# A change to a kernel

A Trainium2 kernel in raw Bass. Each change is traced through the code before it is run; then its result is given, and at the end why.

## The inputs

From the reference program:

~~~python
kernel_name = 'mk_seq_postln_d2_jaxref_r8_e1a34d'
~~~

The reference program's inputs, by name, type and shape:

~~~text
L0_attn_x: float32 [2, 512, 256]
L0_attn_Wq: float32 [256, 256]
L0_attn_Wk: float32 [256, 256]
L0_attn_Wv: float32 [256, 256]
L0_attn_Wo: float32 [256, 256]
L0_ffn_SU_ug: float32 [256]
L0_ffn_SU_dp: float32 [1024]
L0_ffn_Wscale_ug: float32 [2048]
L0_ffn_Wscale_dp: float32 [256]
L0_ffn_W_up: float32 [1024, 256]
L0_ffn_W_gate: float32 [1024, 256]
L0_ffn_W_down: float32 [256, 1024]
L1_attn_w_qkv: float32 [3072, 256]
L1_attn_w_out: float32 [256, 2048]
L1_attn_q_norm_w: float32 [64]
L1_attn_k_norm_w: float32 [64]
L1_ffn_w_gate: float32 [1024, 256]
L1_ffn_w_up: float32 [1024, 256]
L1_ffn_w_down: float32 [256, 1024]
~~~

## The kernel

This version passes the check below. Parts that the changes do not touch are left out, as marked.

~~~python
from contextlib import ExitStack
import numpy as np
import concourse.bass as bass
from concourse import mybir
ALU = mybir.AluOpType
ACT = mybir.ActivationFunctionType
AX = mybir.AxisListType
F32 = mybir.dt.float32
F32R = mybir.dt.float32r
BF16 = mybir.dt.bfloat16
P = 128
B, T, C = 2, 512, 256
KB = C // P
TT = T // P
LN_EPS = 1e-5
H0, HD0 = 16, 16
HG = 4
NHG = H0 // HG
# ... lines 19 to 21 left out
PART_BLOCKS = [[0], [1], [2, 3]]
PART_AT = [(W0_AT[kbs[0]], sum(T - kb * P for kb in kbs)) for kbs in PART_BLOCKS]
INTER = 1024
NI = INTER // P
KV, REP, HD1 = 8, 4, 64
WIN = 64
NQ = T // WIN
GW = (REP + 1) * HD1
GV = GW + HD1
GN = GW + HD1
# ... lines 32 to 46 left out
EARLY_AT = [NI + 5, NI + 6, NI + 7]
EARLY = len(EARLY_AT)
SLOTS = 3
FLAG = 2
# ... lines 51 to 58 stand in the diff
          + [("qkv", g, "split", "pool") for g in range(KV)]
          + [("wout", i, "split", "pool") for i in range(WOUT_FIRST)]
          + [ch + ("split", "pool") for i in range(len(FFN1_CHUNKS))
# ... lines 62 to 113 stand in the diff
            s.append(("xt", 1, 1))
        if 4 <= n < 4 + KV:
            s.append(("chunk", ("qkv", n - 4)))
        if n == NI + 1:
            s.append(("ln", 1, 0))
        if n == NI + 3:
            s.append(("xt", 2, 0))
        if n in EARLY_AT:
# ... lines 122 to 136 left out
    for n in range(2, B * NI + 2):
        s.append(("ffn", 1, n))
        if n == 2:
            s.append(("xt", 3, 1))
        if n == NI + 1:
# ... lines 142 to 148 stand in the diff
            return ctx.enter_context(nc.semaphore(name))
        def place(scope, name, shape, dt=F32):
            return scope.enter_context(nc.sbuf_tensor(name, [P] + shape, dt))
        def keep(name, shape, dt=F32):
            return place(ctx, name, shape, dt)
        xh = keep("x_t_high", [B, KB, T], F32R)
        xl = keep("x_t_low", [B, KB, T], F32R)
        with ExitStack() as s:
            place(s, "below_work", [TT * C], F32)
            dtmp = place(s, "down_scaled", [2, 512], F32)
        with ExitStack() as s:
            place(s, "below_pair", [TT * C], F32)
            pair = place(s, "ug0_sum_difference", [1024], F32)
        xn = keep("x_rows", [B * TT, C])
        raw = keep("raw_chunks", [SLOTS, 1024])
        ident = keep("identity", [P])
        had = keep("hadamard", [P], F32R)
        eye2 = keep("eye_twice", [P], BF16)
        wmask = keep("window_mask", [2, 512], BF16)
        sign_ug = keep("sign_ug", [KB])
        sign_dp = keep("sign_dp", [NI])
# ... lines 170 to 175 stand in the diff
        var_eps = keep("ln_var_eps", [TT])
        rstd = keep("ln_rstd", [TT])
        rs0 = keep("row_sums0", [TT, HG])
# ... lines 179 to 185 left out
        with ExitStack() as s:
            place(s, "below_tree", [4096], F32)
            tree = place(s, "down_tree", [2, NI, C], F32)
        with ExitStack() as s:
# ... lines 190 to 194 left out
            ktl = place(s, "k_t_low", [2, T], F32R)
            pr = place(s, "probs", [4, 4, P], F32)
            end_b = nc.sbuf_base
# ... lines 198 to 204 stand in the diff
            qkvl = place(s, "qkv_low", [KV, KB * GV], F32R)
            end_b = nc.sbuf_base
        with ExitStack() as s:
# ... lines 208 to 212 left out
        hold_b = keep("place_b", [(max(end_a, end_b, end_c) - nc.sbuf_base + 3) // 4])
        base_c = nc.sbuf_base
        with ExitStack() as s:
# ... lines 216 to 232 stand in the diff
            v1 = place(s, "v1_rows", [5, 2, TT, HD1], F32)
            rot1 = place(s, "rope_cos_part", [TT, GW], F32)
            ssq = place(s, "square_sums", [TT * (REP + 1)], F32)
# ... lines 236 to 256 left out
        for layer, at in ((0, ffn0_at), (1, ffn1_at)):
# ... lines 258 to 263 left out
        full = [sem(f"bank{i}_full") for i in range(8)]
        emptied_ = [sem(f"bank{i}_emptied") for i in range(8)]
        ch_in = [sem(f"chunk_in{i}") for i in range(SLOTS)]
# ... lines 267 to 273 stand in the diff
        tree_in = sem("tree_in")
        tables_in = sem("tables_in")
        stored = sem("rows_stored")
# ... lines 277 to 285 left out
        hi_done = sem("high_of_bank")
# ... lines 287 to 289 left out
        dn_lo = sem("down0_low_done")
# ... lines 291 to 301 left out
        def chunk_wait(eng, key):
            k = CHUNK_NO[key]
            kind, low = CHUNKS[k][2:]
            if kind != "copy":
                eng.wait_ge(ch_hi, counted(k, lambda c: c[2] != "copy"))
            eng.wait_ge(ch_lo[low], counted(k, lambda c: c[3] == low))
        def emptied(eng, *keys):
            for key in keys:
                bank, n = job[key]
                eng.wait_ge(emptied_[bank], n + 1)
        after_out = {}
        unmarked = []
        hi_no = {}
        block = ctx.enter_context(nc.Block())
        @block.tensor
        def _(pe):
            def claim(key, bank=None):
                if bank is None:
                    bank = ring_at[0] % RING
                    ring_at[0] += 1
                job[key] = (bank, fills[bank])
                if fills[bank]:
                    pe.wait_ge(emptied_[bank], fills[bank])
                fills[bank] += 1
                for out in unmarked:
                    after_out[out] = key
                unmarked.clear()
                return ps[:, bank, :], full[bank]
            def three(o, a, b_, first, last, **kw):
                (ah_, al_), (bh_, bl_) = a, b_
                nc.tensor.matmul(o, ah_, bh_, start=first, stop=False, **kw)
                nc.tensor.matmul(o, ah_, bl_, start=False, stop=False, **kw)
                return nc.tensor.matmul(o, al_, bh_, start=False, stop=last, **kw)
            acc = {}
            def x_ready(layer, b):
                if layer == 0:
# ... lines 338 to 354 stand in the diff
                    o, done = claim(("v0", b, half_))
                    for t2 in range(2):
                        t = 2 * half_ + t2
                        for kb in range(KB):
                            mm = three(o[:, t2 * C:(t2 + 1) * C],
# ... lines 360 to 389 stand in the diff
                    acc["pv0"] = claim(("pv0", b, hg), 6)
                    emptied(pe, ("v0", b, 0), ("v0", b, 1))
                    pe.wait_ge(vaug_set, 1)
                o, done = acc["pv0"]
                for kb in (2 * half_, 2 * half_ + 1):
# ... lines 395 to 401 stand in the diff
                    mm.then_inc(done, 1)
            def turn0(b, hg):
                emptied(pe, ("pv0", b, hg))
                pe.wait_ge(const_in["identity"], 16)
                o, done = claim(("turn0", b, hg), 7)
                for t in range(TT):
                    mm = nc.tensor.transpose(o[:, t * P:(t + 1) * P], osb[:, t * P:(t + 1) * P], ident[:])
                mm.then_inc(done, 1)
            def at0(b):
                emptied(pe, *[("turn0", b, hg) for hg in range(NHG)])
                for kb in range(KB):
                    o, done = claim(("at0", b, kb))
                    for t in range(TT):
                        mm = nc.tensor.transpose(o[:, t * P:(t + 1) * P], an[:, t, kb * P:(kb + 1) * P], ident[:])
                    mm.then_inc(done, 1)
            def wo0(b):
                emptied(pe, *[("at0", b, kb) for kb in range(KB)])
                for half_ in range(2):
                    o, done = claim(("y", 0, b, half_))
                    for t2 in range(2):
                        t = 2 * half_ + t2
                        for kb in range(KB):
                            mm = three(o[:, t2 * C:(t2 + 1) * C],
                                       (ath[:, kb, t * P:(t + 1) * P], atl[:, kb, t * P:(t + 1) * P]),
                                       (w0h[:, 1, kb, C:2 * C], w0l[:, 1, kb, C:2 * C]), kb == 0, kb == KB - 1)
                    mm.then_inc(done, 1)
            def xt(layer, b):
                pe.wait_ge(xn_done, (layer - 1) * B + b + 1)
                for kb in range(KB):
                    o, done = claim(("xt", layer, b, kb))
                    for t in range(TT):
                        mm = nc.tensor.transpose(o[:, t * P:(t + 1) * P], xn[:, b * TT + t, kb * P:(kb + 1) * P],
                                                 ident[:])
                    mm.then_inc(done, 1)
            def prep_ug(c):
                chunk_wait(pe, ("ug0", c))
                for m in range(KB):
                    o, done = claim(("prep_ug", c, m))
                    nc.tensor.matmul(o, had[:], ph[:, m * 512:(m + 1) * 512], start=True, stop=False)
                    nc.tensor.matmul(o, had[:], pl[:, m * 512:(m + 1) * 512], start=False, stop=True).then_inc(done, 1)
# ... lines 442 to 510 left out
            def scores1(k, half_):
# ... lines 512 to 519 left out
                for q4 in range(4):
# ... lines 521 to 523 left out
                    for z, (qt, kt) in enumerate(((qth, kth), (qth, ktl), (qtl, kth))):
                        for h2 in range(2):
# ... lines 526 to 529 left out
                            if q4 == 3 and z == 2:
                                mm.then_inc(done, 1)
            def turn_p(k, c):
# ... lines 533 to 536 left out
                mm.then_inc(done, 1)
            def pv1(k, half_):
# ... lines 539 to 542 left out
                for q4 in range(4):
                    for h2 in range(2):
                        cols = slice(q4 * P, (q4 + 1) * P)
                        mm = nc.tensor.matmul(o[64 * h2:64 * h2 + 64, cols],
                                              v1[:, k % 5, 1 - q4 % 2, 2 * half_ + q4 // 2, :],
                                              prt[:, 2 * half_ + h2, cols], start=True, stop=True)
                mm.then_inc(done, 1)
            acc1 = {}
            def out1(k, half_):
# ... lines 552 to 554 left out
                if half_ == 0:
                    chunk_wait(pe, ("wout", k))
                emptied(pe, ("pv1", k, half_))
                o, done = acc1[half_]
                for t2 in range(2):
                    t = 2 * half_ + t2
                    for hp in range(2):
                        mm = three(o[:, t2 * C:(t2 + 1) * C],
# ... lines 563 to 566 left out
                if g == KV - 1:
                    mm.then_inc(done, 1)
                unmarked.append((k, half_))
            in_pass = dict(proj1=proj1, turn1k=turn1k, turn1q=turn1q, scores1=scores1, turn_p=turn_p, pv1=pv1, out1=out1)
            def attn1(k):
# ... lines 572 to 580 stand in the diff
            bank, n = job[key]
            eng.wait_ge(full[bank], n + 1)
            return ps[:, bank, :], emptied_[bank]
        def filled(eng, key):
            bank, n = job[key]
            eng.wait_ge(full[bank], n + 1)
# ... lines 587 to 605 left out
        def _(sp):
            def load_chunk(n):
                k = LOADS[n]
                name, c = CHUNKS[k][:2]
                if n >= SLOTS:
                    chunk_wait(sp, CHUNKS[LOADS[n - SLOTS]][:2])
                sp.dma_start(raw[:, n % SLOTS, 0:CHUNK_COLS[name]],
                             dram[name][:, c % KV if name == "wout" else c, :]).then_inc(ch_in[n % SLOTS], 16)
            def load_const(tile, name):
# ... lines 615 to 620 stand in the diff
            for tile, name in ((ident, "identity"), (scale_dp, "scale_dp"), (sign_dp, "sign_dp"),
                               (scale_ug, "scale_ug"), (sign_ug, "sign_ug")):
                load_const(tile, name)
            load_chunk(SLOTS + 1)
            sp.dma_start(xn[:, 0:TT, :], dram["x_rows"][:, 0:TT, :]).then_inc(rows_in[0], 16)
            for n in range(SLOTS + 2, len(LOADS)):
                if CHUNKS[LOADS[n]][0] == "msk":
                    chunk_wait(sp, ("ug0", 3))
                    sp.dma_start(xn[:, TT:, :], dram["x_rows"][:, TT:, :]).then_inc(rows_in[1], 16)
                    filled(sp, ("y", 0, B - 1, 1))
                    sp.dma_start(ctab[:], dram["cos_sin"]).then_inc(tables_in, 16)
                    sp.dma_start(nw[:], dram["norm_w"]).then_inc(tables_in, 16)
                load_chunk(n)
            for b in range(B):
                sp.wait_ge(xn_done, 3 * B + b + 1)
                sp.dma_start(out[:, b * TT:(b + 1) * TT, :], xn[:, b * TT:(b + 1) * TT, :]).then_inc(stored, 16)
            sp.wait_ge(stored, 16 * B)
        @block.scalar
        def _(act):
            def high(key, dst, **scale):
                o, _ = take(act, key)
                hi_no[key] = len(hi_no) + 1
                if scale:
                    nc.scalar.activation(dst, o, ACT.Copy, **scale).then_inc(hi_done, 1)
                else:
                    nc.scalar.copy(dst, o).then_inc(hi_done, 1)
            def chunk(key):
                k = CHUNK_NO[key]
                name, c, kind, low = CHUNKS[k]
# ... lines 650 to 653 left out
                elif kind == "pair":
                    act.wait_ge(pair_done, c + 1)
                    src = pair[:]
                else:
# ... lines 658 to 677 stand in the diff
                for h4 in (0, 2):
                    o, done = take(act, ("scores0", b, hg, part, h4))
                    nc.scalar.activation(wt[:, hg % 2, h4, at:at + w], o[:, 0:w], ACT.Relu,
                                         bias=bias0[:]).then_inc(done, 1)
            def pv0(b, hg, half_):
# ... lines 683 to 688 left out
                nc.scalar.copy(osb[:], o).then_inc(done, 1)
            def at0(b):
                for kb in range(KB):
                    high(("at0", b, kb), ath[:, kb, :])
            def xt(layer, b):
                for kb in range(KB):
                    high(("xt", layer, b, kb), xh[:, b, kb, :])
            def prep_ug(c):
                act.wait_ge(const_in["sign_ug"], 16)
                for m in range(KB):
                    high(("prep_ug", c, m), ug0h[:, c, m * 512:(m + 1) * 512], scale=sign_ug[:, m:m + 1])
            def prep_down(c):
                for m in range(2):
                    emptied(act, ("prep_down", c, m))
                    nc.scalar.copy(dn0h[:, c, m * 512:(m + 1) * 512], dtmp[:, m, :]).then_inc(dn_hi, 1)
            def ffn(layer, n):
# ... lines 705 to 716 left out
                nc.scalar.copy(hh[:, n % 3, :], hf[:, n % 2, :]).then_inc(hh_done, 1)
            def proj1(k, t):
                rows_free(act, k)
                o, done = take(act, ("proj1", k, t))
                nc.scalar.copy(qraw[:, k % 2, t, :], o[:, 0:GV]).then_inc(done, 1)
# ... lines 722 to 729 left out
            def turn1q(k, hp):
                o, _ = take(act, ("turn1q", k, hp))
                hi_no["turn1q", k, hp] = len(hi_no) + 1
                nc.scalar.copy(qth[:, k % 2, :, hp, :], o.rearrange("p (qb w) -> p qb w", qb=NQ)).then_inc(hi_done, 1)
# ... lines 734 to 740 left out
            def turn_p(k, c):
                o, done = take(act, ("turn1p", k, c))
                nc.scalar.copy(prt[:, c, :], o).then_inc(done, 1)
            def pv1(k, half_):
                o, _ = take(act, ("pv1", k, half_))
                hi_no[("pv1", k, half_)] = len(hi_no) + 1
                nc.scalar.copy(ah[:, :, half_ * 256:(half_ + 1) * 256].rearrange("p hp (q w) -> p q hp w", q=4),
                               o.rearrange("p (q hp w) -> p q hp w", q=4, hp=2)).then_inc(hi_done, 1)
# ... lines 749 to 753 left out
            in_pass = dict(proj1=proj1, turn1k=turn1k, turn1q=turn1q, turn_p=turn_p, pv1=pv1, squares=squares,
                            exps=exps, wout=wout)
            def attn1(k):
# ... lines 757 to 765 stand in the diff
        def _(dve):
            links = [0]
            def link(ins):
# ... lines 769 to 771 left out
            def low(key, dst, hi, o=None):
                o_, done = take(dve, key)
                dve.wait_ge(hi_done, hi_no[key])
                nc.vector.tensor_tensor(dst, o_ if o is None else o(o_), hi.bitcast(F32), ALU.subtract).then_inc(
                    done, 1)
            def chunk(key):
# ... lines 778 to 787 left out
                else:
                    r = raw_chunk(dve, k)
                if kind != "copy":
# ... lines 791 to 798 stand in the diff
                    last = nc.vector.tensor_copy(eye2[:], r)
# ... lines 800 to 813 stand in the diff
                    o, done = take(dve, ("scores0", b, hg, part, h4))
                    nc.vector.tensor_scalar(wt[:, hg % 2, h4, at:at + w], o[:, 0:w], -ATTN_THRESHOLD, 0.0,
                                            ALU.add, ALU.max).then_inc(done, 1)
            def turn0(b, hg):
                o, done = take(dve, ("turn0", b, hg))
                ov = o.rearrange("p (t h w) -> p t h w", t=TT, h=HG)
# ... lines 820 to 826 stand in the diff
                for kb in range(KB):
                    low(("at0", b, kb), atl[:, kb, :], ath[:, kb, :])
            def xt(layer, b):
                for kb in range(KB):
                    low(("xt", layer, b, kb), xl[:, b, kb, :], xh[:, b, kb, :])
            def ln(layer, b):
                if layer == 0:
                    dve.wait_ge(rows_in[b], 16)
                for half_ in range(2):
                    o, done = take(dve, ("y", layer, b, half_))
                    at = b * TT + 2 * half_
                    nc.vector.tensor_tensor(xn[:, at:at + 2, :], o.rearrange("p (t c) -> p t c", t=2),
                                            xn[:, at:at + 2, :], ALU.add).then_inc(done, 1)
# ... lines 840 to 842 left out
                    for t in (2 * half_, 2 * half_ + 1):
                        last = nc.vector.bn_aggr(mv[:, t, :], stats[:, t, :])
                last.then_inc(ln_var, 1)
                dve.wait_ge(ln_var, layer * B + b + 1)
                dve.wait_ge(ln_rstd, layer * B + b + 1)
                for t in range(TT):
                    at = b * TT + t
                    last = nc.vector.tensor_scalar(xn[:, at, :], xn[:, at, :], mv[:, t, 0:1], rstd[:, t:t + 1],
                                                   ALU.subtract, ALU.mult)
                last.then_inc(xn_done, 1)
            def prep_ug(c):
                dve.wait_ge(const_in["sign_ug"], 16)
                for m in range(KB):
                    key = ("prep_ug", c, m)
                    o, done = take(dve, key)
                    dve.wait_ge(hi_done, hi_no[key])
                    cols = slice(m * 512, (m + 1) * 512)
                    nc.vector.scalar_tensor_tensor(out=ug0l[:, c, cols], in0=o, scalar=sign_ug[:, m:m + 1],
                                                   in1=ug0h[:, c, cols].bitcast(F32), op0=ALU.mult,
                                                   op1=ALU.subtract).then_inc(done, 1)
            def prep_down(c):
                dve.wait_ge(const_in["sign_dp"], 16)
# ... lines 865 to 931 left out
            def normed(k):
# ... lines 933 to 945 left out
                nc.vector.tensor_tensor(
                    qn[:, :, 0:REP * HD1].rearrange("p t (h d) -> p t h d", d=HD1),
                    rot1[:, :, 0:REP * HD1].rearrange("p t (h d) -> p t h d", d=HD1),
                    inverse[:, :, 0:REP, :].to_broadcast([P, TT, REP, HD1]), ALU.mult).then_inc(qn_done, 1)
# ... lines 950 to 954 left out
            def probs(k, c):
                emptied(dve, ("scores1", k, c))
                link(nc.vector.reciprocal(pinv[:, c, :], psum1[:, c, :]))
                nc.vector.tensor_tensor(pr[:, c], pr[:, c],
                                        pinv[:, c, :].rearrange("p (q a) -> p q a", a=1).to_broadcast([P, 4, P]),
                                        ALU.mult).then_inc(pr_done[c], 1)
# ... lines 961 to 969 left out
            in_pass = dict(turn1k=turn1k, turn1q=turn1q, pv1=pv1, maxima=maxima, probs=probs, cosines=cosines,
                           square_sums=square_sums, normed=normed, values1=values1, rope_sums=rope_sums)
            def attn1(k):
# ... lines 973 to 979 stand in the diff
            dve.wait_ge(vaug_zero, 1)
            nc.vector.memset(vaug[:, :, :, HD0:HD0 + 1], 1.0).then_inc(vaug_set, 1)
            def tree_step():
                for name in ("scale_ug", "scale_dp"):
                    dve.wait_ge(const_in[name], 16)
# ... lines 985 to 992 stand in the diff
        def _(pool):
            links = [0]
            def link(ins):
# ... lines 996 to 998 left out
            def tree_step():
                pool.wait_ge(tree_in, 16)
                for n, st in enumerate((4, 2, 1)):
# ... lines 1002 to 1004 left out
                    last = nc.gpsimd.tensor_tensor(o[:, :, 1, :], a[:, :, 0, :], a[:, :, 1, :], ALU.subtract)
                    if st > 1:
                        link(last)
                last.then_inc(tree_done, 1)
            def pair_step(c):
                if c:
                    chunk_wait(pool, ("ug0", c - 1))
                else:
                    pool.wait_ge(dn_lo, 4)
                r = raw_chunk(pool, CHUNK_NO["ug0", c])
                nc.gpsimd.tensor_tensor(pair[:, 0:512], r[:, 0:512], r[:, 512:1024], ALU.add)
                nc.gpsimd.tensor_tensor(pair[:, 512:1024], r[:, 0:512], r[:, 512:1024], ALU.subtract).then_inc(
                    pair_done, 1)
            def chunk(key):
                k = CHUNK_NO[key]
# ... lines 1020 to 1024 left out
                pool.wait_ge(ch_hi, counted(k, lambda x: x[2] != "copy"))
                nc.gpsimd.tensor_tensor(dst, r, hi.bitcast(F32), ALU.subtract).then_inc(ch_lo["pool"], 1)
            def scores0(b, hg, part):
# ... lines 1028 to 1032 left out
            def prep_down(c):
                for m in range(2):
                    cols = slice(m * 512, (m + 1) * 512)
                    pool.wait_ge(dn_hi, 2 * c + m + 1)
                    nc.gpsimd.tensor_tensor(dn0l[:, c, cols], dtmp[:, m, :], dn0h[:, c, cols].bitcast(F32),
                                            ALU.subtract).then_inc(dn_lo, 1)
            def ln(layer, b):
                pool.wait_ge(ln_var, layer * B + b + 1)
                link(nc.gpsimd.tensor_scalar(var_eps[:], mv[:, :, 1], LN_EPS, None, ALU.add))
                nc.gpsimd.tensor_tensor(rstd[:], var_eps[:], half[:, 0:TT], ALU.pow).then_inc(ln_rstd, 1)
            def sines(k):
# ... lines 1044 to 1050 left out
                sv = sin5[:].rearrange("p t (h z d) -> p t h z d", h=REP + 1, z=2)
                ov = rot2[:].rearrange("p t (h z d) -> p t h z d", h=REP + 1, z=2)
                for z in range(2):
                    last = nc.gpsimd.tensor_tensor(ov[:, :, :, z, :], rv[:, :, :, 1 - z, :], sv[:, :, :, z, :], ALU.mult)
                last.then_inc(sin_done, 1)
# ... lines 1056 to 1065 left out
            def attn1(k):
                for step, behind, *part in GPSIMD_PASS:
                    if has(k - behind):
                        in_pass[step](k - behind, *part)
# ... lines 1070 to 1090 stand in the diff
    first = np.where(near & (j >= WIN), 0.0, MASKED).astype(f)
    msk = np.zeros((P, 1, 1024), f)
    msk[:, 0] = np.tile(np.concatenate([first] + [plain] * 7, axis=1), (2, 1))
    eye = np.zeros((P, 1, P), f)
    eye[:, 0] = np.tile(np.eye(WIN, dtype=f), (2, 2))
    inv = (f(1.0) / f(10000.0) ** (np.arange(0, HD1, 2, dtype=f) / f(HD1))).astype(f)
    ang = np.arange(T, dtype=f)[:, None] * inv[None, :]
    emb = np.concatenate([ang, ang], axis=-1)
    sign = np.where(np.arange(HD1) < HD1 // 2, f(-1.0), f(1.0))
    tab = np.stack([np.cos(emb), np.sin(emb) * sign])
# ... lines 1101 to 1107 stand in the diff
    }
def kernel(L0_attn_x, L0_attn_Wq, L0_attn_Wk, L0_attn_Wv, L0_attn_Wo, L0_ffn_SU_ug, L0_ffn_SU_dp, L0_ffn_Wscale_ug,
           L0_ffn_Wscale_dp, L0_ffn_W_up, L0_ffn_W_gate, L0_ffn_W_down, L1_attn_w_qkv, L1_attn_w_out,
# ... lines 1111 to 1126 left out
    w0 = np.stack([np.concatenate([k_rows(L0_attn_Wq), k_rows(L0_attn_Wk)], axis=2),
# ... lines 1128 to 1150 left out
    feed, dram = {}, {}
# ... lines 1152 to 1154 left out
        dram[name] = nc.dram_tensor("in_" + name, v.shape, mybir.dt.from_np(v.dtype), kind="ExternalInput").ap()
# ... lines 1156 to 1159 left out
~~~

## The check

Each version is built for the chip and then run in the instruction-level simulator with its race detector on. The run must end, and the outputs must be finite and agree with the reference within bounds. A version can fail by a data race, a semaphore race, a deadlock, NaN or inf, wrong values, a read of memory that it has not written, or a refusal by the build. The simulator fills memory that was never written with NaN and refuses most reads of bytes that still belong to an earlier tile. The race detector takes semaphore waits and drains, with what follows from them, as order. Queue order serves between TensorE's matmuls and transposes, except in the row-tile case below; on another engine it does not order a compute instruction's write after an earlier compute instruction's read, whatever the distance. It also counts as data races, when nothing orders them, two engines on one PSUM bank and 32-partition quadrant, reads included; two matmuls from different row tiles of one tiling mode into one bank and quadrant; and two Pool instructions in which different Q7 cores both read or both write the same 16 partitions, the cores being counted from each operand's start partition. A wait on an engine's compute instruction covers its earlier compute instructions. Most reads of SBUF or PSUM bytes last written under another tensor's name are refused, padding included.

## Change 1, to the kernel above

~~~diff
--- before.py
+++ after.py
@@ -51,8 +51,7 @@
 RING = 6
 FFN1_CHUNKS = [("ug1", c) for c in range(4)] + [("down1", c) for c in range(2)]
 WOUT_FIRST = NIT + 1 - next(step[1] for step in SCALAR_PASS if step[0] == "wout")
-CHUNKS = ([("x", 0, "split", "dve"), ("w0", 0, "split", "dve"), ("sel", 0, "copy", "dve"),
-           ("sel", 1, "copy", "dve"), ("w0", 1, "split", "dve"), ("x", 1, "split", "dve"),
+CHUNKS = ([("x", 0, "split", "dve"), ("w0", 0, "split", "dve"), ("w0", 1, "split", "dve"), ("x", 1, "split", "dve"),
            ("had", 0, "copy", "dve"), ("down0", 0, "tree", "dve"), ("down0", 1, "tree", "dve")]
           + [("ug0", c, "pair", "dve") for c in range(4)]
           + [("msk", 0, "copy", "dve"), ("eye", 0, "copy", "dve")]
@@ -62,52 +61,37 @@
              for ch in [FFN1_CHUNKS[i]] + [("wout", WOUT_FIRST + i)] * (WOUT_FIRST + i < NIT)])
 LOADS = [k for k, ch in enumerate(CHUNKS) if ch[2] != "tree"]
 CHUNK_NO = {(name, c): k for k, (name, c, _, _) in enumerate(CHUNKS)}
-CHUNK_COLS = {"x": 1024, "w0": 1024, "sel": 1024, "had": P, "down0": 1024, "ug0": 1024, "msk": 1024, "eye": P,
+CHUNK_COLS = {"x": 1024, "w0": 1024, "had": P, "down0": 1024, "ug0": 1024, "msk": 1024, "eye": P,
               "qkv": KB * GV, "wout": 512, "ug1": 1024, "down1": 1024}
 def counted(k, wanted):
     return sum(1 for ch in CHUNKS[:k + 1] if wanted(ch))
 def has(i):
     return 0 <= i < NIT
-def program_steps():
-    s = [("chunk", ("x", 0)), ("chunk", ("w0", 0)), ("chunk", ("sel", 0)), ("chunk", ("sel", 1)), ("qk0", 0),
-         ("chunk", ("w0", 1)), ("stack0", 0, 0), ("v0", 0), ("tree",), ("chunk", ("x", 1)), ("chunk", ("had", 0))]
-    for n in range(B * NHG + 1):
-        now, last, then = divmod(n, NHG), divmod(n - 1, NHG), divmod(n + 1, NHG)
-        if n == 1:
-            s.append(("chunk", ("down0", 0)))
-        if 2 <= n <= 5:
-            s.append(("pair", n - 2))
-        for part in range(3):
-            if n < B * NHG:
-                s.append(("scores0",) + now + (part,))
-            if n and part < 2:
-                s.append(("pv0",) + last + (part,))
-            if n == 1 and part == 0:
-                s.append(("prep_down", 0))
-        if n == 1:
-            s.append(("chunk", ("down0", 1)))
-        if 2 <= n <= 5:
-            s.append(("chunk", ("ug0", n - 2)))
-        if n + 1 < B * NHG:
-            if n + 1 == NHG:
-                s.append(("qk0", 1))
-            s.append(("stack0",) + then)
-        if n == 1:
-            s.append(("prep_down", 1))
-        if 2 <= n <= 5:
-            s.append(("prep_ug", n - 2))
-        if n == NHG:
-            s.append(("v0", 1))
-        if n == NHG + 1:
-            s.append(("at0", 0))
-        if n:
-            s.append(("turn0",) + last)
-        if n == B * NHG - 1:
-            s += [("wo0", 0), ("ln", 0, 0)]
-        if n == B * NHG:
-            s.append(("xt", 1, 0))
-    s += [("at0", 1), ("ffn", 0, 0), ("wo0", 1), ("ln", 0, 1), ("ffn", 0, 1), ("chunk", ("msk", 0)),
-          ("chunk", ("eye", 0)), ("rope_tables",)]
+WHEN = {("chunk", "x", 0): -9.0, ("chunk", "w0", 0): -8.0, ("qk0", 0, 0): -7.0, ("qk0", 0, 1): -6.0,
+        ("chunk", "w0", 1): -5.0, ("v0", 0): -4.0, ("scales",): -3.9, ("tree",): -3.8, ("chunk", "x", 1): -3.7,
+        ("chunk", "had", 0): -3.6, ("chunk", "down0", 0): 0.50, ("prep_down", 0): 0.75, ("chunk", "down0", 1): 1.45,
+        ("prep_down", 1): 1.80, ("qk0", 1, 0): 2.35, ("qk0", 1, 1): 2.85, ("v0", 1): 3.55, ("at0", 0): 5.35,
+        ("wo0", 0): 7.00, ("ln", 0, 0): 7.01, ("xt", 1, 0): 8.90}
+PER_UNIT = {("scores0", 0): 0.0, ("scores0", 1): 0.20, ("scores0", 2): 0.40, ("pv0", 0): 1.10, ("pv0", 1): 1.30,
+            ("turn0",): 1.92}
+PER_CHUNK = {("pair", "ug0"): 1.95, ("chunk", "ug0"): 2.45, ("prep_ug", "ug0"): 2.85}
+SHIFTED = {"tensor": {}, "scalar": {}, "vector": {}, "gpsimd": {}}
+def attn0_steps(engine):
+    shift = SHIFTED[engine]
+    timed = []
+    for key, at in WHEN.items():
+        timed.append((at + shift.get(key, 0.0), len(timed), (key[0], key[1:]) if key[0] == "chunk" else key))
+    for key, at in PER_UNIT.items():
+        for n in range(B * NHG):
+            timed.append((n + at + shift.get(key, 0.0), len(timed), key[:1] + divmod(n, NHG) + key[1:]))
+    for key, at in PER_CHUNK.items():
+        for c in range(4):
+            timed.append((c + at + shift.get(key, 0.0), len(timed),
+                          ("chunk", ("ug0", c)) if key[0] == "chunk" else (key[0], c)))
+    return [step for _, _, step in sorted(timed)]
+def later_steps():
+    s = [("at0", 1), ("ffn", 0, 0), ("wo0", 1), ("ln", 0, 1), ("ffn", 0, 1), ("chunk", ("msk", 0)),
+         ("chunk", ("eye", 0)), ("rope_tables",)]
     for n in range(2, B * NI + 2):
         s.append(("ffn", 0, n))
         if n == 3:
@@ -142,7 +126,7 @@
             s.append(("ln", 3, 0))
     s.append(("ln", 3, 1))
     return s
-STEPS = program_steps()
+LATER = later_steps()
 def post_ln_two_layers(nc, dram, out):
     with ExitStack() as ctx:
         def sem(name):
@@ -170,6 +154,7 @@
         scale_ug = keep("scale_ug", [2 * NI])
         scale_dp = keep("scale_dp", [C])
         bias0 = keep("bias_threshold", [1])
+        parity = keep("head_parity", [2])
         half = keep("minus_half", [REP * (REP + 1)])
         stats = keep("ln_stats", [TT, 6])
         mv = keep("ln_mean_var", [TT, 2])
@@ -198,7 +183,6 @@
         hold_a = keep("place_a", [(max(end_a, end_b) - nc.sbuf_base + 3) // 4])
         with ExitStack() as s:
             wt = place(s, "weights_t", [2, HG, W0_COLS], F32)
-            sel = place(s, "selectors", [2, 1024], F32R)
             end_a = nc.sbuf_base
         with ExitStack() as s:
             qkvh = place(s, "qkv_high", [KV, KB * GV], F32R)
@@ -216,17 +200,15 @@
             w0h = place(s, "w0_high", [2, KB, 512], F32R)
             w0l = place(s, "w0_low", [2, KB, 512], F32R)
             w0_end = nc.sbuf_base
-            qkh = place(s, "qk0_high", [2, KB, T], F32R)
-            qkl = place(s, "qk0_low", [2, KB, T], F32R)
-            stk = place(s, "qk0_stacks", [2, 2, 2, T], F32R)
+            q0h = place(s, "q0_high", [KB, T], F32R)
+            q0l = place(s, "q0_low", [KB, T], F32R)
+            k0h = place(s, "k0_high", [KB, 2, T], F32R)
+            k0l = place(s, "k0_low", [KB, 2, T], F32R)
             vaug = place(s, "v0_and_ones", [TT, H0, 32], F32)
             osb = place(s, "out0_t", [T], F32)
             an = place(s, "out0_rows", [TT, C], F32)
-            prep_at = (nc.sbuf_base - base_c) // 4
             ath = place(s, "out0_t_high", [KB, T], F32R)
             atl = place(s, "out0_t_low", [KB, T], F32R)
-        with ExitStack() as s:
-            place(s, "below_prep", [prep_at], F32)
             ph = place(s, "prep_high", [1024], F32R)
             pl = place(s, "prep_low", [1024], F32R)
         with ExitStack() as s:
@@ -267,7 +249,7 @@
         ch_hi = sem("chunk_high")
         ch_lo = {"dve": sem("chunk_low_dve"), "pool": sem("chunk_low_pool")}
         const_in = {name: sem("in_" + name) for name in
-                    ("identity", "sign_ug", "sign_dp", "scale_ug", "scale_dp")}
+                    ("identity", "parity", "sign_ug", "sign_dp", "scale_ug", "scale_dp")}
         scales_set = sem("scales_set")
         pair_done = sem("ug0_pair_done")
         rows_in = [sem(f"x_rows_in{b}") for b in range(B)]
@@ -338,17 +320,16 @@
                     chunk_wait(pe, ("x", b))
                 else:
                     emptied(pe, *[("xt", layer, b, kb) for kb in range(KB)])
-            def qk0(b):
+            def qk0(b, m):
                 x_ready(0, b)
                 chunk_wait(pe, ("w0", 0))
-                for z in range(2):
-                    for m in range(KB):
-                        o, done = claim(("qk0", b, z, m))
-                        for kb in range(KB):
-                            at = z * C + m * P
-                            mm = three(o, (w0h[:, 0, kb, at:at + P], w0l[:, 0, kb, at:at + P]),
-                                       (xh[:, b, kb, :], xl[:, b, kb, :]), kb == 0, kb == KB - 1)
-                        mm.then_inc(done, 1)
+                for z in (1, 0):
+                    o, done = claim(("qk0", b, z, m))
+                    for kb in range(KB):
+                        at = z * C + m * P
+                        mm = three(o, (w0h[:, 0, kb, at:at + P], w0l[:, 0, kb, at:at + P]),
+                                   (xh[:, b, kb, :], xl[:, b, kb, :]), kb == 0, kb == KB - 1)
+                    mm.then_inc(done, 1)
             def v0(b):
                 chunk_wait(pe, ("w0", 1))
                 for half_ in range(2):
@@ -360,30 +341,23 @@
                                        (xh[:, b, kb, t * P:(t + 1) * P], xl[:, b, kb, t * P:(t + 1) * P]),
                                        (w0h[:, 1, kb, 0:C], w0l[:, 1, kb, 0:C]), kb == 0, kb == KB - 1)
                     mm.then_inc(done, 1)
-            def stack0(b, hg):
-                chunk_wait(pe, ("sel", 1))
-                for z in range(2):
-                    emptied(pe, ("qk0", b, z, hg // 2))
-                    for j2 in range(2):
-                        j = (2 * hg + j2) % 4
-                        o, done = claim(("stack0", b, hg, z, j2))
-                        sv = sel[:].rearrange("p z (j l m) -> p z j l m", j=4, l=2)
-                        nc.tensor.matmul(o, sv[:, z, j, 0, :], qkh[:, z, hg // 2, :], start=True, stop=False)
-                        nc.tensor.matmul(o, sv[:, z, j, 1, :], qkl[:, z, hg // 2, :], start=False,
-                                         stop=True).then_inc(done, 1)
             def scores0(b, hg, part):
+                m, odd = divmod(hg, 2)
                 if part == 0:
-                    emptied(pe, *[("stack0", b, hg, z, j2) for z in range(2) for j2 in range(2)])
-                for h4 in range(HG):
-                    o, done = claim(("scores0", b, hg, part, h4))
-                    r = slice(64 * (h4 % 2), 64 * (h4 % 2) + 64)
-                    at = 0
-                    for kb in PART_BLOCKS[part]:
-                        w = T - kb * P
-                        mm = nc.tensor.matmul(o[:, at:at + w], stk[r, hg % 2, 1, h4 // 2, kb * P:(kb + 1) * P],
-                                              stk[r, hg % 2, 0, h4 // 2, kb * P:T], start=True, stop=True)
-                        at += w
-                    mm.then_inc(done, 1)
+                    emptied(pe, ("qk0", b, 0, m), ("qk0", b, 1, m))
+                heads = [claim(("scores0", b, hg, part, h4)) for h4 in range(HG)]
+                at = 0
+                for kb in PART_BLOCKS[part]:
+                    w = T - kb * P
+                    keys = slice(kb * P, (kb + 1) * P)
+                    for z, (kt, qt) in enumerate(((k0h, q0h), (k0l, q0h), (k0h, q0l))):
+                        for h4 in range(HG):
+                            r = slice(32 * h4, 32 * h4 + 32)
+                            mm = nc.tensor.matmul(heads[h4][0][:, at:at + w], kt[r, m, odd, keys], qt[r, m, kb * P:T],
+                                                  start=z == 0, stop=z == 2)
+                            if kb == PART_BLOCKS[part][-1] and z == 2:
+                                mm.then_inc(heads[h4][1], 1)
+                    at += w
             def pv0(b, hg, half_):
                 n = b * NHG + hg
                 if half_ == 0:
@@ -395,7 +369,7 @@
                     pe.wait_ge(w_mask, TT * n + kb + 1)
                     for h4 in range(HG):
                         w = T - kb * P
-                        mm = nc.tensor.matmul(o[32 * h4:32 * h4 + 32, kb * P:T], vaug[:, kb, HG * hg + h4, :],
+                        mm = nc.tensor.matmul(o[32 * h4:32 * h4 + 32, kb * P:T], vaug[:, kb, 8 * (hg // 2) + 2 * h4 + hg % 2, :],
                                               wt[:, hg % 2, h4, W0_AT[kb]:W0_AT[kb] + w],
                                               start=kb == 0, stop=kb == TT - 1, skip_group_check=True)
                 if half_:
@@ -572,9 +546,9 @@
                 for step, behind, *part in TENSOR_PASS:
                     if has(k - behind):
                         in_pass[step](k - behind, *part)
-            do = dict(qk0=qk0, v0=v0, stack0=stack0, scores0=scores0, pv0=pv0, turn0=turn0, at0=at0, wo0=wo0, xt=xt,
+            do = dict(qk0=qk0, v0=v0, scores0=scores0, pv0=pv0, turn0=turn0, at0=at0, wo0=wo0, xt=xt,
                       prep_ug=prep_ug, prep_down=prep_down, ffn=ffn, attn1=attn1)
-            for step, *args in STEPS:
+            for step, *args in attn0_steps("tensor") + LATER:
                 if step in do:
                     do[step](*args)
         def take(eng, key):
@@ -615,6 +589,7 @@
                 sp.dma_start(tile[:], dram[name]).then_inc(const_in[name], 16)
             for n in range(SLOTS):
                 load_chunk(n)
+            load_const(parity, "parity")
             sp.dma_start(tree[:, 0].rearrange("p a b -> p (a b)"),
                          dram["down0"].rearrange("p c n -> p (c n)")).then_inc(tree_in, 16)
             load_chunk(SLOTS)
@@ -658,20 +633,22 @@
                     act.wait_ge(tree_done, 1)
                     src = tree[:, 1, 4 * c:4 * c + 4, :].rearrange("p a b -> p (a b)")
                 nc.scalar.copy(chunk_target(name, c)[0], src).then_inc(ch_hi, 1)
-            def qk0(b):
-                for z in range(2):
-                    for m in range(KB):
-                        high(("qk0", b, z, m), qkh[:, z, m, :])
+            def qk0(b, m):
+                act.wait_ge(const_in["parity"], 16)
+                if b:
+                    filled(act, ("scores0", b - 1, 2 * m + 1, 2, HG - 1))
+                o, _ = take(act, ("qk0", b, 1, m))
+                for odd in range(2):
+                    last = nc.scalar.activation(k0h[:, m, odd, :], o, ACT.Copy, scale=parity[:, odd:odd + 1])
+                hi_no["qk0", b, 1, m] = len(hi_no) + 1
+                last.then_inc(hi_done, 1)
+                high(("qk0", b, 0, m), q0h[:, m, :], scale=float(HD0) ** -0.5)
             def v0(b):
                 act.wait_ge(vaug_zero, 1)
                 for half_ in range(2):
                     o, done = take(act, ("v0", b, half_))
                     nc.scalar.copy(vaug[:, 2 * half_:2 * half_ + 2, :, 0:HD0],
                                    o.rearrange("p (t h d) -> p t h d", t=2, h=H0)).then_inc(done, 1)
-            def stack0(b, hg):
-                for j2 in range(2):
-                    o, done = take(act, ("stack0", b, hg, 0, j2))
-                    nc.scalar.copy(stk[:, hg % 2, 0, j2, :], o).then_inc(done, 1)
             def scores0(b, hg, part):
                 act.wait_ge(bias_set, 1)
                 at, w = PART_AT[part]
@@ -757,9 +734,9 @@
                 for step, behind, *part in SCALAR_PASS:
                     if has(k - behind):
                         in_pass[step](k - behind, *part)
-            do = dict(chunk=chunk, qk0=qk0, v0=v0, stack0=stack0, scores0=scores0, pv0=pv0, at0=at0, xt=xt,
+            do = dict(chunk=chunk, qk0=qk0, v0=v0, scores0=scores0, pv0=pv0, at0=at0, xt=xt,
                       prep_ug=prep_ug, prep_down=prep_down, ffn=ffn, attn1=attn1)
-            for step, *args in STEPS:
+            for step, *args in attn0_steps("scalar") + LATER:
                 if step in do:
                     do[step](*args)
         @block.vector
@@ -791,8 +768,6 @@
                     dve.wait_ge(ch_hi, counted(k, lambda x: x[2] != "copy"))
                     hi, dst = chunk_target(name, c)
                     last = nc.vector.tensor_tensor(dst, r, hi.bitcast(F32), ALU.subtract)
-                elif name == "sel":
-                    last = nc.vector.tensor_copy(sel[:, c, :], r)
                 elif name == "had":
                     last = nc.vector.tensor_copy(had[:], r)
                 elif name == "eye":
@@ -800,14 +775,23 @@
                 else:
                     last = nc.vector.tensor_copy(wmask[:].rearrange("p a b -> p (a b)"), r)
                 last.then_inc(ch_lo["dve"], 1)
-            def qk0(b):
-                for z in range(2):
-                    for m in range(KB):
-                        low(("qk0", b, z, m), qkl[:, z, m, :], qkh[:, z, m, :])
-            def stack0(b, hg):
-                for j2 in range(2):
-                    o, done = take(dve, ("stack0", b, hg, 1, j2))
-                    nc.vector.tensor_copy(stk[:, hg % 2, 1, j2, :], o).then_inc(done, 1)
+            def qk0(b, m):
+                dve.wait_ge(const_in["parity"], 16)
+                if b:
+                    filled(dve, ("scores0", b - 1, 2 * m + 1, 2, HG - 1))
+                for z in (1, 0):
+                    o, done = take(dve, ("qk0", b, z, m))
+                    dve.wait_ge(hi_done, hi_no["qk0", b, z, m])
+                    if z:
+                        for odd in range(2):
+                            last = nc.vector.scalar_tensor_tensor(
+                                out=k0l[:, m, odd, :], in0=o, scalar=parity[:, odd:odd + 1],
+                                in1=k0h[:, m, odd, :].bitcast(F32), op0=ALU.mult, op1=ALU.subtract)
+                    else:
+                        last = nc.vector.scalar_tensor_tensor(
+                            out=q0l[:, m, :], in0=o, scalar=float(HD0) ** -0.5, in1=q0h[:, m, :].bitcast(F32),
+                            op0=ALU.mult, op1=ALU.subtract)
+                    last.then_inc(done, 1)
             def scores0(b, hg, part):
                 at, w = PART_AT[part]
                 for h4 in (1, 3):
@@ -820,7 +804,8 @@
                 link(nc.vector.tensor_scalar(rs0[:], ov[:, :, :, HD0], ATTN_EPS, None, ALU.add))
                 link(nc.vector.reciprocal(ri0[:], rs0[:]))
                 nc.vector.tensor_tensor(
-                    an[:, :, 64 * hg:64 * hg + 64].rearrange("p t (h d) -> p t h d", h=HG), ov[:, :, :, 0:HD0],
+                    an[:].rearrange("p t (m h z d) -> p m z t h d", m=2, h=HG, z=2)[:, hg // 2, hg % 2],
+                    ov[:, :, :, 0:HD0],
                     ri0[:].rearrange("p t (h a) -> p t h a", a=1).to_broadcast([P, TT, HG, HD0]),
                     ALU.mult).then_inc(done, 1)
             def at0(b):
@@ -973,7 +958,7 @@
                 for step, behind, *part in VECTOR_PASS:
                     if has(k - behind):
                         in_pass[step](k - behind, *part)
-            do = dict(chunk=chunk, qk0=qk0, stack0=stack0, scores0=scores0, turn0=turn0, at0=at0, xt=xt, ln=ln,
+            do = dict(chunk=chunk, qk0=qk0, scores0=scores0, turn0=turn0, at0=at0, xt=xt, ln=ln,
                       prep_ug=prep_ug, prep_down=prep_down, ffn=ffn, rope_tables=rope_tables, attn1=attn1)
             nc.vector.memset(bias0[:], -ATTN_THRESHOLD).then_inc(bias_set, 1)
             nc.vector.memset(vaug[:], 0.0).then_inc(vaug_zero, 1)
@@ -985,8 +970,8 @@
                 nc.vector.tensor_scalar(scale_ug[:], scale_ug[:], float(C) ** -0.5, None, ALU.mult)
                 nc.vector.tensor_scalar(scale_dp[:], scale_dp[:], float(INTER) ** -0.5, None,
                                         ALU.mult).then_inc(scales_set, 1)
-            do["tree"] = tree_step
-            for step, *args in STEPS:
+            do["scales"] = tree_step
+            for step, *args in attn0_steps("vector") + LATER:
                 if step in do:
                     do[step](*args)
         @block.gpsimd
@@ -1070,21 +1055,13 @@
             do = dict(tree=tree_step, pair=pair_step, chunk=chunk, scores0=scores0, prep_down=prep_down, ln=ln, attn1=attn1)
             nc.gpsimd.memset(half[:], -0.5).then_inc(half_set, 1)
             pool.wait_ge(half_set, 1)
-            for step, *args in STEPS:
+            for step, *args in attn0_steps("gpsimd") + LATER:
                 if step in do:
                     do[step](*args)
 def constants():
     f = np.float32
     p = np.arange(P)
     had = np.array([[(-1.0) ** bin(i & j).count("1") for j in range(P)] for i in range(P)], f)
-    sel = np.zeros((P, 2, 4, 2, P), f)
-    for j in range(4):
-        for par in range(2):
-            for copy in range(4):
-                for i in range(HD0):
-                    row, col = HD0 * (2 * j + par) + i, 64 * par + HD0 * copy + i
-                    sel[row, 0, j, copy % 2, col] = 1.0
-                    sel[row, 1, j, copy // 2, col] = float(HD0) ** -0.5
     q, j = np.arange(WIN)[:, None], np.arange(P)[None, :]
     near = (j > q) & (j <= q + WIN)
     plain = np.where(near, 0.0, MASKED).astype(f)
@@ -1101,7 +1078,7 @@
     return {
         "identity": np.eye(P, dtype=f),
         "had": had.reshape(P, 1, P),
-        "sel": sel.reshape(P, 2, 1024),
+        "parity": np.stack([p // HD0 % 2 == 0, p // HD0 % 2 == 1], axis=1).astype(f),
         "msk": msk,
         "eye": eye,
         "cos_sin": np.ascontiguousarray(tab.reshape(2, TT, P, HD1).transpose(2, 0, 1, 3)).astype(f),
~~~

### Trace

1. The hunks, in order.
 - CHUNKS and CHUNK_COLS drop both `sel` chunks.
 - `program_steps` becomes `attn0_steps(engine)` (timed keys, all shifts empty) plus `later_steps`.
 - `parity`, [2] words, is added. `sel`, `qkh`, `qkl` and `stk` go, and `q0h`, `q0l`, `k0h`, `k0l` come. `ph` and `pl` now lie after `atl`.
 - Semaphore `in_parity` is added.
 - PE: `qk0(b, m)` claims two ring banks and `stack0` goes. `scores0` claims four banks and uses K=32 row tiles with three passes. `pv0` takes a new head index.
 - SP loads `parity`.
 - ScalarE and VectorE: `qk0(b, m)` evacuates k twice with the parity scale, with `filled` waits for b=1.
 - VectorE: `turn0` output is permuted, and `tree_step` is registered as `scales`.
 - Every engine but SP iterates the new list, and the constants change.

2. Chunks. Removing `sel` from CHUNKS also changes LOADS and the `counted` values for `ch_lo["dve"]` of the chunks listed behind it, since these are computed from the list. No printed step names `("chunk", ("sel", ...))` any more. The `chunk_wait(pe, ("sel", 1))` goes with `stack0`. VectorE still handles x0, w0 0, w0 1, x1, had in list order: times -9, -8, -5, -3.7, -3.6. These match CHUNKS order.

3. Space in the third region. Before: `qkh` 2048 words + `qkl` 2048 + `stk` 4096 = 8192, with `ph`/`pl` overlaid on `ath`/`atl`. Now: `q0h` 1024 + `q0l` 1024 + `k0h` 2048 + `k0l` 2048 = 6144, plus 2048 words for `ph` and `pl` no longer overlaid, again 8192. `parity` adds 8 bytes of data. No growth worth a sum.

4. Is `parity` written before it is read? SP does `load_const(parity, "parity")` with +16, and both readers in `qk0` wait `const_in["parity"], 16`. The array is [P, 2], matching the tile. The scale operand is [P, 1] fp32 in SBUF, starting at partition 0. Closed.

5. Head layout. In block m, head 8m+2*h4+odd occupies rows 32*h4+16*odd. Parity row p//16%2 zeroes the other head's 16 rows of k, so a K=32 product over `r` gives one head. `vaug` index `8 * (hg // 2) + 2 * h4 + hg % 2` is the same head. `an` columns split as (m h z d) = 2·4·2·16 = 256, and the slice [hg//2, hg%2] leaves p t h d, also matching. The q scale of 0.25 is applied to high and low alike, and low = scale·o − high on both q and k. The arithmetic closes.

6. Row tiles. Do two row tiles meet in one bank? `heads` has four distinct ring banks, since RING is 6, and bank h4 receives only rows 32*h4. Before reuse, `claim` waits `emptied_[bank]`. In part 2 the two key blocks go to disjoint columns of one bank from the same row tile. Start/stop run z=0..2 to completion before the next block, so cleared bits do no damage. No conflict.

7. First trips of the schedule: qk0(0,0) at -7, qk0(0,1) at -6, v0 at -4, scores0 n=0 at 0, 0.2, 0.4. ScalarE fills k high, increments `hi_done`, then q high. VectorE waits those numbers and increments the bank's emptied. With b=0 no `filled` wait exists. PE's scores0 waits both emptied keys. prep_down is at 0.75 and 1.80, after its chunks at 0.50 and 1.45. Pool's pair(0) at 1.95 comes after its prep_down(1) at 1.80, so `dn_lo` reaches 4. These trips progress.

8. qk0(1,0) at 2.35. Both evacuating engines do `filled(act, ("scores0", b - 1, 2 * m + 1, 2, HG - 1))` with m=0: scores0(0,1,2,3), issued by PE at 1+0.40 = 1.40. That is earlier than 2.35 on PE. The last matmul's increment covers earlier reads; the Trainium skill's "TensorE: Matmul & The Clock Gate" says matmuls complete in program order. The overwrite of block 0 is ordered.

9. qk0(1,1) at 2.85. With m=1 the wait names scores0(0,3,2,3), and n=3 part 2 stands at 3+0.40 = 3.40. So the step at 2.85 on ScalarE and on VectorE waits for PE work placed later. Can PE reach 3.40 without those engines?

10. PE from 2.85 on. qk0(1,1) comes first in the tie with prep_ug(0), having the lower index, and it claims ring banks r and r+1 for z=1 and z=0. prep_ug(0) claims r+2 and r+3. At 3.00 scores0(0,3,0) claims four: r+4, r+5, r, r+1. The third claim runs `pe.wait_ge(emptied_[bank], fills[bank])` for bank r, whose latest fill is qk0(1,1) z=1.

11. Who increments `emptied_[r]` for that fill? Only VectorE's `last.then_inc(done, 1)` in `qk0(1, 1)`. That sits behind VectorE's `filled` wait, and also behind `hi_done` from ScalarE, which has the same `filled` wait in front of it. `filled` is `eng.wait_ge(full[bank], n + 1)`, the exact fill number of scores0(0,3,2,3). Only that matmul, after its own claim, brings the count there. No earlier fill meets it.

12. Could another engine or a shift break the cycle? `SHIFTED` is empty for all four, so the positions are equal. Pool evacuates no PSUM. Dropping the tie with prep_ug would not help either: qk0's two banks plus four for part 0 fill the ring, and part 1 at 3.20 would wait for bank r. The cycle PE → VectorE/ScalarE → PE holds for every timing.

13. The remaining places. `ph` reuse at 3.45 comes after prep_ug(0) at 2.85, and at0(0) at 5.35 lies later. Both lie beyond the stall on the evacuating engines and do not matter first. v0(1) at 3.55 likewise.

14. Weighing. Nothing before 2.85 shows a race, a missing write or an illegal operand in the printed lines. The certain fault is the wait of qk0(1,1) on scores0(0,3,2,3), which PE cannot issue because its ring banks are held by qk0(1,1). The forecast is a deadlock in the first attention pass.

Verdict before the run: it deadlocks (chance of passing: 3 in 100).

### Result

The version deadlocked.

~~~text
DeadlockException: Deadlock detected!
simulate(): machine quiescent with 5 timeline(s) still parked — deadlock:
  Core 0: ACT waits for PE, PE waits for ACT.
  Core 0: ACT is stuck at I-5311 (EventSemaphore, just before kernel.py:642): bank3_full (Sem103) is 9 and must be >= 11. PE I-463 (Matmult, kernel.py:356) would add 1, but comes 34 instructions after I-423, where PE is stuck; 69 more instructions would add to it.
  Core 0: PE is stuck at I-423 (EventSemaphore, just before kernel.py:356): bank0_emptied (Sem108) is 8 and must be >= 9. ACT I-5325 (Activation, kernel.py:657) would add 1, but comes 9 instructions after I-5311, where ACT is stuck; 71 more instructions would add to it.
  Core 0: SP is stuck at I-5107 (EventSemaphore, just before kernel.py:604): chunk_high (Sem119) is 7 and must be >= 10. ACT I-5340 (TensorCopy, kernel.py:635) would add 1, but comes 18 instructions after I-5311, where ACT is stuck; 32 more instructions would add to it.
  Core 0: DVE is stuck at I-6972 (EventSemaphore, just before kernel.py:787): bank3_full (Sem103) is 9 and must be >= 11. PE I-463 (Matmult, kernel.py:356) would add 1, but comes 34 instructions after I-423, where PE is stuck; 69 more instructions would add to it.
  Core 0: PL is stuck at I-8668 (EventSemaphore, just before kernel.py:1016): bank4_emptied (Sem112) is 8 and must be >= 9. ACT I-5323 (Activation, kernel.py:657) would add 1, but comes 8 instructions after I-5311, where ACT is stuck; 70 more instructions would add to it.
~~~

## Why change 1 failed

Another version passed the same check. Against the failing version (the hunks that bear on the fault; 6 others are left out):

~~~diff
--- before.py
+++ after.py
@@ -69,12 +69,11 @@
     return 0 <= i < NIT
 WHEN = {("chunk", "x", 0): -9.0, ("chunk", "w0", 0): -8.0, ("qk0", 0, 0): -7.0, ("qk0", 0, 1): -6.0,
         ("chunk", "w0", 1): -5.0, ("v0", 0): -4.0, ("scales",): -3.9, ("tree",): -3.8, ("chunk", "x", 1): -3.7,
-        ("chunk", "had", 0): -3.6, ("chunk", "down0", 0): 0.50, ("prep_down", 0): 0.75, ("chunk", "down0", 1): 1.45,
-        ("prep_down", 1): 1.80, ("qk0", 1, 0): 2.35, ("qk0", 1, 1): 2.85, ("v0", 1): 3.55, ("at0", 0): 5.35,
+        ("chunk", "had", 0): -3.6, ("chunk", "down0", 0): 0.50, ("prep_down", 0): 0.75, ("pair", 0): 1.5,
+        ("chunk", "ug0", 0): 3.0, ("prep_ug", 0): 3.6, ("qk0", 1, 0): 2.35, ("qk0", 1, 1): 4.35, ("v0", 1): 4.60, ("at0", 0): 5.35,
         ("wo0", 0): 7.00, ("ln", 0, 0): 7.01, ("xt", 1, 0): 8.90}
 PER_UNIT = {("scores0", 0): 0.0, ("scores0", 1): 0.20, ("scores0", 2): 0.40, ("pv0", 0): 1.10, ("pv0", 1): 1.30,
             ("turn0",): 1.92}
-PER_CHUNK = {("pair", "ug0"): 1.95, ("chunk", "ug0"): 2.45, ("prep_ug", "ug0"): 2.85}
 SHIFTED = {"tensor": {}, "scalar": {}, "vector": {}, "gpsimd": {}}
 def attn0_steps(engine):
     shift = SHIFTED[engine]
~~~

The schedule puts `("qk0", 1, 1): 2.85` before scores0(0,3,2) at 3 + 0.40 = 3.40. On ScalarE and VectorE, qk0(1,1) begins with `filled(..., ("scores0", b - 1, 2 * m + 1, 2, HG - 1))`, the last claim of that step.

Counting ring claims from 0, with two for each prep_down as its two halves suggest (its PE lines are left out), qk0(1,1) takes claims 48 and 49, prep_ug(0) 50 and 51, and scores0(0,3) 52 to 63. Claim 63 is bank 3's eleventh fill, which matches `bank3_full` at 9 needing 11. Claim 54 reuses bank 0 and needs claim 48 emptied, the ninth emptying, which matches `bank0_emptied` at 8 needing 9. Only VectorE's `last.then_inc(done, 1)` in qk0(1,1) gives the ninth, and it stands behind the same wait. The message names ACT I-5325 as an adder for bank 0. By the code that is likely the emptying of claim 54 itself, the tenth, so the sharper cycle is PE against VectorE.

The repair moves `("qk0", 1, 1)` to 4.35, after 3.40 and before its first use at 6.0. That cures the order and silences nothing. The rule is from the code: a wait must not precede, in the evacuating engine's queue, the emptying that its producer needs. The printed waits would hang a chip too (not run).

The trace in hindsight. The forecast was right. Steps 9 to 11 decided it: the wait on work at 3.40 placed at 2.85, the third claim of scores0(0,3,0) on bank r, and VectorE as the only engine to empty it. The result fits r = 0: bank 0 needs a ninth emptying, bank 3 an eleventh fill. Step 12's argument without the tie also recounts: scores0(0,3,0) would take claims 50 to 53 and part 1 would meet bank 0 at claim 54. The result leaves the race closing of step 6 untested past the stall.

To carry over. When a per-engine timed schedule replaces a shared step list, compare each `filled` wait's position with that of the work it names, and count the ring claims between them: an evacuating engine must not wait for a later fill before emptying a bank that fill's engine needs.
